# A change to a kernel

A Trainium2 kernel in Tile. Each change is traced through the code before it is run; then its result is given, and at the end why.

## The inputs

The reference program's inputs, by name, type and shape:

~~~text
x: float32 [3125, 256]
src: int32 [53125]
dst: int32 [53125]
edge_type_200: int32 [53125]
edge_weight: float32 [53125]
L0_gnn_Ws: float32 [4, 256, 64]
L0_gnn_bs: float32 [4, 64]
L0_gnn_aw: float32 [4, 129]
L0_gnn_ab: float32 [4]
L0_ffn_gate_w: float32 [256, 16]
L0_ffn_gate_b: float32 [16]
L0_ffn_w1: float32 [16, 256, 512]
L0_ffn_w2: float32 [16, 256, 512]
L0_ffn_w3: float32 [16, 512, 256]
L1_gnn_rel_emb: float32 [200, 256]
L1_gnn_weight_neighbor: float32 [256, 256]
L1_gnn_a: float32 [768, 1]
L1_gnn_W3: float32 [768, 768]
L1_gnn_loop_weight: float32 [256, 256]
L1_gnn_evolve_loop_weight: float32 [256, 256]
L1_ffn_attention_mask: float32 [8, 1, 1, 256]
L1_ffn_wr: float32 [256, 1]
L1_ffn_br: float32 [1]
L1_ffn_w1: float32 [256, 1024]
L1_ffn_b1: float32 [1024]
L1_ffn_w2: float32 [1024, 256]
L1_ffn_b2: float32 [256]
~~~

## The kernel

This version passes the check below. Parts that the changes do not touch are left out, as marked.

~~~python
from contextlib import ExitStack
import concourse.bass as bass
import concourse.tile as tile
from concourse import mybir
from concourse.bass import ds
from concourse._compat import with_exitstack
from concourse.masks import make_identity
F32 = mybir.dt.float32
BF16 = mybir.dt.bfloat16
F16 = mybir.dt.float16
I32 = mybir.dt.int32
AF = mybir.ActivationFunctionType
OP = mybir.AluOpType
AX = mybir.AxisListType
ENG = mybir.EngineType
P = 128
EPS = 1e-5
class _Kernel:
    def __init__(self, ctx, tc, a, out):
        self.ctx, self.tc, self.nc, self.a, self.out = ctx, tc, tc.nc, a, out
        self.N, self.D = a["x"].shape
        self.E = a["src"].shape[0]
        self.NT = -(-self.N // P)
        self.NP = self.NT * P
# ... lines 25 to 27 left out
        self.SC, self.SJ, self.CH = 32, 8, 8
# ... lines 29 to 43 left out
        self.half = self.N // 2
        self.main = ctx.enter_context(tc.tile_pool(name="main", bufs=1))
# ... lines 46 to 49 left out
        self.dram = ctx.enter_context(
            tc.tile_pool(name="dram", bufs=1, space=bass.MemoryType.DRAM)
        )
    def ps_a(self, name):
        return self.psum.tile([P, 1024], F32, tag="A", name=name, bufs=2)
    def ps_b(self, name):
        return self.psum.tile([P, 512], F32, tag="B", name=name, bufs=4)
    def row_bcast(self, dst, src, n, offset=0):
        ap = bass.AP(tensor=src.tensor, offset=src.offset + offset, ap=[[0, P], [1, n]])
        self.nc.sync.dma_start(dst, ap)
# ... lines 60 to 64 left out
        for ins in loads:
# ... lines 66 to 69 left out
        self.ident = c.tile([P, P], F32, name="ident")
        make_identity(nc, self.ident)
        self.ones = c.tile([P, P], F32, name="ones")
        nc.vector.memset(self.ones, 1.0)
        self.before = c.tile([P, P], F32, name="before")
# ... lines 75 to 82 left out
        nc.gpsimd.iota(iota_i, pattern=[[1, 512]], base=0, channel_multiplier=0)
        self.iota = c.tile([P, 512], F32, name="iota")
        nc.vector.tensor_copy(self.iota, iota_i)
        part_i = self.work.tile([P, 1], I32, name="part_i", bufs=1)
        nc.gpsimd.iota(part_i, pattern=[[1, 1]], base=0, channel_multiplier=1)
# ... lines 88 to 91 left out
        self.norow = c.tile([P, 1], F32, name="norow")
# ... lines 93 to 97 left out
        nc, NT = self.nc, self.NT
        self.x = self.main.tile([P, NT, self.D], F32, name="x")
        full = self.N // P
# ... lines 101 to 107 left out
    def layer_norm(self, name):
        xn = self.normed(name)
        self.norm_tiles(xn, 0, self.NT)
        return xn
    def normed(self, name):
        return self.main.tile([P, self.NT, self.D], F32, tag="xn", name=name)
    def norm_tiles(self, xn, t0, t1):
        nc = self.nc
        mv = self.work.tile([P, self.NT, 2], F32, name="ln_mv", bufs=2)
        for t in range(t0, t1):
            st = self.work.tile([P, 6], F32, name="ln_st", bufs=4)
            nc.vector.bn_stats(st, self.x[:, t, :])
            nc.vector.bn_aggr(mv[:, t, :], st)
        rs = self.work.tile([P, self.NT], F32, name="ln_rs", bufs=2)
        nc.scalar.activation(rs[:, t0:t1], mv[:, t0:t1, 1], AF.Sqrt, bias=self.eps)
        nc.vector.reciprocal(rs[:, t0:t1], rs[:, t0:t1])
        for t in range(t0, t1):
            nc.vector.tensor_scalar(
                xn[:, t, :], self.x[:, t, :], mv[:, t, 0:1], rs[:, t : t + 1],
                op0=OP.subtract, op1=OP.mult,
            )
# ... lines 129 to 138 left out
        cum = pool.tile([P, nb, cols], F32, name=f"{name}_cum")
# ... lines 140 to 145 left out
        ps = self.ps_b(f"{name}_ps")
        nc.tensor.matmul(ps[:, :nb], self.before, cnt, start=True, stop=True)
        ps2 = self.ps_b(f"{name}_ps2")
# ... lines 149 to 158 left out
        base = pool.tile([P, nb], F32, name=f"{name}_base")
# ... lines 160 to 175 left out
        rows, rest = divmod(self.E, EC)
# ... lines 177 to 188 left out
    def sort_constants(self, c):
        nc, EC, NT = self.nc, self.EC, self.NT
        NS, C, NK = self.NS, self.SC, self.NK
        def row(name, pattern, n, dt, base=0, mult=0):
# ... lines 193 to 197 left out
        J, KC = self.SJ, NK // self.CH
        with self.tc.tile_pool(name="rows", bufs=1) as rows:
# ... lines 200 to 204 left out
        self.room = c.tile([P, NT], F32, name="room")
        nc.vector.memset(self.room, float(self.tiles[0] * P // self.CH))
        nc.vector.memset(self.room[:, NT - 1 :], float(self.tiles[-1] * P // self.CH))
        self.num_p = num_p.rearrange("p (r j) -> p r j", j=J)
# ... lines 209 to 227 left out
        with self.tc.tile_pool(name=f"{name}_init", bufs=1) as pool:
# ... lines 229 to 238 left out
        with self.tc.tile_pool(name=f"{name}_init", bufs=1) as pool:
# ... lines 240 to 245 left out
    def sort_edges(self, pool, rp, name, seg, other, value, bits, tab, help, roomy):
        nc, tc, EC, NT, MT, OT = self.nc, self.tc, self.EC, self.NT, self.MT, self.OT
        NS, C, NK, CH, J = self.NS, self.SC, self.NK, self.CH, self.SJ
        KC, PT = NK // CH, P // CH
        assert CH == 8 and PT == 16
        V = tab.shape[1] // CH
        st = {}
        def tl(shape, dt, nm, at=rp, **kw):
            return at.tile(shape, dt, name=f"{name}_{nm}", **kw)
        def tmp(dt, nm="tmp"):
            return rp.tile([P, EC], dt, tag="row", name=f"{name}_{nm}", bufs=16 if roomy else 7)
        def load_in():
# ... lines 258 to 275 left out
            if bits:
                for i, (sh, m) in enumerate(((0, 2047), (11, 2047), (22, 1023))):
                    v = tmp(I32)
                    nc.vector.tensor_scalar(
                        v, vi, sh, m, op0=OP.logical_shift_right, op1=OP.bitwise_and
# ... lines 281 to 286 left out
        def places():
# ... lines 288 to 334 left out
            base = small("base")
# ... lines 336 to 341 left out
            pos = tl([P, EC], F32, "pos")
            nc.vector.tensor_scalar(pos, bf, float(NT), 8191.0, op0=OP.is_ge, op1=OP.mult)
            for b in range(NT):
# ... lines 345 to 348 left out
                cum = tmp(F32, "cum")
# ... lines 350 to 393 left out
            at = tl([P, NS, KC], F32, "at")
            for s in range(NS):
                ge = tl([P, KC, 2 * NT], F32, "ge", bufs=2)
# ... lines 397 to 414 left out
            to = tl([P, NS * KC], I32, "to", pool)
# ... lines 416 to 429 left out
            pi = tmp(I32)
# ... lines 431 to 443 left out
        sent = []
        def move(s, mp):
            pp, kp, dig, to = st["pp"], st["kp"], st["dig"], st["to"]
            ps = self.ps_b(f"{name}_mv")
            for j0 in range(0, C, J):
                t0 = s * C + j0
                hp = tl([P, P, J], F16, "hp", mp, bufs=3)
# ... lines 451 to 454 left out
                hk = tl([P, NK, J], F16, "hk", mp, bufs=2)
# ... lines 456 to 482 left out
        def load():
            nb, m = self.KB, MT // self.KB
            st["idx"] = self.main.tile([P, MT], I32, tag="idx", name=f"{name}_idx")
            st["row"] = self.main.tile([P, MT], F32, tag="row", name=f"{name}_row")
            st["val"] = self.main.tile([P, MT], F32, tag="val", name=f"{name}_val")
            wide = [self.dram.tile([MT, P], BF16, name=f"{name}_w{i}") for i in range(1 + (not bits))]
            with tc.tile_pool(name=f"{name}_back", bufs=1) as bp:
                tk = bp.tile([P, nb, P, V], F16, name=f"{name}_tk")
                rows = tab[: MT * PT, :].rearrange("(k a) (e v) -> k (a e) v", a=PT, v=V)
                for i in range(nb):
                    ld = nc.sync.dma_start(tk[:m, i], rows[i * m : (i + 1) * m])
                    for s in sent:
                        tc.add_manual_dep(
                            ld.ins, s.ins.name,
                            mybir.DependencyInfo(
                                mybir.DependencyClass.Sync, mybir.DependencyReason.DATA
                            ),
                            reason="sorted records",
                        )
                def turned(v):
                    pt = self.psum.tile([P, 1024], F16, tag="B", name=f"{name}_pt", bufs=4)
                    for i in range(nb):
                        nc.tensor.transpose(
                            pt[:, i * P : i * P + m], tk[:m, i, :, v], self.ident_h[:m, :m]
                        )
                    return pt[:, : nb * P].rearrange("p (i k) -> p i k", k=P)[:, :, :m]
                def kept(t):
                    return t.rearrange("p (i k) -> p i k", k=m)
                nc.vector.tensor_scalar(
                    kept(st["idx"]), turned(0), float(self.half), None, op0=OP.add
                )
                nc.vector.tensor_scalar(kept(st["row"]), turned(1), -1.0, None, op0=OP.add)
                for i, w in enumerate(wide):
                    wb = bp.tile([P, nb, P], BF16, name=f"{name}_wb{i}")
                    nc.vector.tensor_copy(wb[:m], tk[:m, :, :, 1 + i])
                    nc.sync.dma_start(w.rearrange("(i k) p -> k i p", k=m), wb[:m])
                if bits:
                    d = [bp.tile([P, MT], I32, name=f"{name}_d{v}") for v in range(3)]
                    for v in range(3):
                        nc.vector.tensor_copy(kept(d[v]), turned(2 + v))
                    self.join_bits(st["val"].bitcast(I32), d)
                else:
                    nc.vector.tensor_copy(kept(st["val"]), turned(2))
            st["wide"] = wide
            return st
# ... lines 528 to 549 left out
    def edges_beyond(self, name, st, table, width, near, W, message, sums):
        nc, tc, V, nv = self.nc, self.tc, st["V"], near.shape[2]
        PT = P // self.CH
# ... lines 553 to 559 left out
        with tc.If(more > 0):
            with tc.tile_pool(name=f"{name}_far", bufs=1) as pool:
                def tl(nm, shape, dt=F32):
                    return pool.tile([P] + shape, dt, name=f"{name}_{nm}")
                acc = tl("acc", [self.NB, W])
                nc.vector.memset(acc, 0.0)
                with tc.For_i(0, more) as k:
# ... lines 567 to 580 left out
                    rows = tl("rows", [width])
                    nc.gpsimd.indirect_dma_start(
                        out=rows, out_offset=None, in_=table,
                        in_offset=bass.IndirectOffsetOnAxis(ap=idx[:, 0:1], axis=0),
# ... lines 585 to 610 left out
    def edge_stages(self, pool, st, table, width, into, near, others, messages, W, sums, finish):
# ... lines 612 to 626 left out
        def gather(g, b, k, n, head, last):
            if head:
                now[b] = [spread(i, b) for i in range(len(st["wide"]))]
            rows = pool.tile([P, G, into], F32, name="rows", bufs=3)
            for j in range(n):
                nc.gpsimd.indirect_dma_start(
                    out=rows[:, j, :width], out_offset=None, in_=table,
                    in_offset=bass.IndirectOffsetOnAxis(
# ... lines 635 to 637 left out
            sh = [P, n, P]
# ... lines 639 to 643 left out
            lo = (k - self.first[b]) // 2
# ... lines 645 to 668 left out
        def add(g, b, k, n, head, last, oh, msg):
            if head:
                now["sum"] = sums2[:, b % 2 * 512 : (b % 2 + 1) * 512]
            ps = now["sum"]
# ... lines 673 to 684 left out
    def pipelined(self, stages, fill=()):
        groups, done = self.edge_groups(), {}
        fill = iter(fill)
# ... lines 688 to 696 left out
    def heads_features(self):
        nc, a, NT, D = self.nc, self.a, self.NT, self.D
        H, _, O = a["L0_gnn_Ws"].shape
        self.H, self.O = H, O
        HO, C = H * O, D // P
# ... lines 702 to 712 left out
        with self.tc.tile_pool(name="feat", bufs=2) as pool:
            w = pool.tile([P, C, HO + 2 * H], F32, name="w_feat", bufs=1)
            bias = pool.tile([P, HO + 2 * H], F32, name="b_feat", bufs=1)
# ... lines 716 to 746 left out
    def heads_edges(self, st, fill, done):
        nc, NT, H, O, G, MT = self.nc, self.NT, self.H, self.O, self.GRP, self.MT
        HO, W = H * O, self.W0
# ... lines 750 to 770 left out
        with self.tc.tile_pool(name="edge0", bufs=2) as pool:
# ... lines 772 to 804 left out
    def gate(self, pool):
        nc, a, NT, D = self.nc, self.a, self.NT, self.D
        NE = a["L0_ffn_w1"].shape[0]
        C = D // P
# ... lines 809 to 817 left out
        ends = list(range(5, NT - 4, 5)) + [NT - 2, NT]
        def done(b):
# ... lines 820 to 822 left out
            t0, t1 = ends[i - 1] if i else 0, b + 1
# ... lines 824 to 839 left out
    def experts(self, fill):
        nc, tc, a, NT, D = self.nc, self.tc, self.a, self.NT, self.D
        NE, _, HID = a["L0_ffn_w1"].shape
        C, HC = D // P, HID // P
        RT = (2 * self.NP + NE * (P - 1)) // P
        J = self.SJ
        with tc.tile_pool(name="moe", bufs=2) as pool:
            xtab, pr = self.xtab, self.logits
            ytab = self.dram.tile([P * RT, D], F32, name="ytab")
            sh = [P, NT, NE]
# ... lines 850 to 863 left out
            hot, top = [], []
            tmp = big("tmp")
            for i in range(2):
                v, ix, oh = col(f"top{i}"), col(f"ix{i}"), big(f"hot{i}")
                nc.vector.tensor_reduce(v, pr, AX.X, OP.max)
                nc.vector.tensor_tensor(tmp, pr, wide(v), op=OP.is_lt)
                nc.vector.scalar_tensor_tensor(
                    tmp, tmp, float(NE), ie, op0=OP.mult, op1=OP.add
                )
                nc.vector.tensor_reduce(ix, tmp, AX.X, OP.min)
                nc.vector.tensor_scalar(ix, ix, float(NE - 1), None, op0=OP.min)
                nc.vector.tensor_tensor(oh, ie, wide(ix), op=OP.is_equal)
                if i == 0:
                    nc.vector.scalar_tensor_tensor(
                        pr, oh, -2.0, pr, op0=OP.mult, op1=OP.add
                    )
                hot.append(oh)
                top.append(v)
            gs = col("gs")
            nc.vector.tensor_add(gs, top[0], top[1])
            nc.vector.reciprocal(gs, gs)
            for v in top:
                nc.vector.tensor_mul(v, v, gs)
            both = big("both")
            nc.vector.tensor_add(both, hot[0], hot[1])
            cum, bk = self.ranked(pool, lambda e: both[:, :, e], NE, NT, RT, "moe")
            cumv = cum.rearrange("p e t -> p t e")
            NC = 2 * NT
            ni = pool.tile([P, RT * J], I32, name="num_ri", bufs=1)
            nc.gpsimd.iota(ni, pattern=[[1, RT], [0, J]], base=0, channel_multiplier=0)
            num_r = pool.tile([P, RT, J], F16, name="num_r", bufs=1)
            nc.vector.tensor_copy(num_r.rearrange("p r j -> p (r j)"), ni)
            ti = pool.tile([P, 2, NT], I32, name="tok_i", bufs=1)
            nc.gpsimd.iota(ti, pattern=[[0, 2], [P, NT]], base=0, channel_multiplier=1)
            tok = pool.tile([P, NC], F16, name="tok", bufs=1)
            nc.vector.tensor_scalar(
                tok, ti.rearrange("p i t -> p (i t)"), -float(self.half), None, op0=OP.add
            )
            lo = pool.tile([P, NC], F16, name="lo", bufs=1)
            hi = pool.tile([P, NC], F16, name="hi", bufs=1)
            pi = pool.tile([P, NC], I32, name="place", bufs=1)
            for i in range(2):
                pos = col(f"pos{i}")
                nc.vector.tensor_mul(tmp, hot[i], cumv)
                nc.vector.tensor_reduce(pos, tmp, AX.X, OP.add)
                nc.vector.tensor_copy(pi[:, i * NT : (i + 1) * NT], pos)
            place = [pi[:, i * NT : (i + 1) * NT] for i in range(2)]
            bits = pool.tile([P, NC], I32, name="place_b", bufs=1)
            nc.vector.tensor_scalar(bits, pi, P - 1, None, op0=OP.bitwise_and)
            nc.vector.tensor_copy(lo, bits)
            bits = pool.tile([P, NC], I32, name="place_c", bufs=1)
            nc.vector.tensor_scalar(bits, pi, 7, None, op0=OP.logical_shift_right)
            nc.vector.tensor_copy(hi, bits)
            pw = self.ps_b("ps_who")
            for j0 in range(0, NC, J):
                n = min(J, NC - j0)
                hp = pool.tile([P, P, J], F16, name="who_p")
                nc.vector.tensor_tensor(
                    hp[:, :, :n], self.num_p[:, :, :n],
                    lo[:, None, j0 : j0 + n].to_broadcast([P, P, n]), op=OP.is_equal,
                )
                hk = pool.tile([P, RT, J], F16, name="who_k")
                nc.vector.tensor_tensor(
                    hk[:, :, :n], num_r[:, :, :n],
                    hi[:, None, j0 : j0 + n].to_broadcast([P, RT, n]), op=OP.is_equal,
                )
                nc.vector.tensor_tensor(
                    hk[:, :, :n], hk[:, :, :n],
                    tok[:, None, j0 : j0 + n].to_broadcast([P, RT, n]), op=OP.mult,
                )
                for j in range(n):
                    nc.tensor.matmul(
                        pw[:, :RT], hp[:, :, j], hk[:, :, j],
                        start=(j0 + j == 0), stop=(j0 + j == NC - 1),
                    )
            who = pool.tile([P, RT], I32, name="who", bufs=1)
            nc.vector.tensor_scalar(who, pw[:, :RT], float(self.half), None, op0=OP.add)
            expert = pool.tile([1, RT], I32, name="expert", bufs=1)
            nc.vector.tensor_copy(expert, bk)
            live = {}
            def come(k):
                e = self.load_values(expert[0:1, k : k + 1], ENG.SP, NE - 1)[0]
                w12 = pool.tile([P, 2, C, HID], F32, name="w12", bufs=3)
                for i, w in enumerate(("L0_ffn_w1", "L0_ffn_w2")):
# ... lines 948 to 951 left out
                w3 = pool.tile([P, HC, D], F32, name="w3", bufs=4)
# ... lines 953 to 956 left out
                nc.gpsimd.indirect_dma_start(
                    out=xg, out_offset=None, in_=xtab,
                    in_offset=bass.IndirectOffsetOnAxis(ap=who[:, k : k + 1], axis=0),
                )
                live[k] = w12, w3, self.transposed(xg, D, "x_t", evac=nc.vector.tensor_copy)
            def hidden(k):
                w12, w3, xt = live.pop(k)
                ph = self.ps_a("ps_h")
                for i in range(2):
                    for c in range(C):
                        nc.tensor.matmul(
                            ph[:, i * HID : (i + 1) * HID], xt[:, c, :], w12[:, i, c, :],
                            start=(c == 0), stop=(c == C - 1),
                        )
                hid = pool.tile([P, HID], F32, name="hid")
                nc.scalar.activation(hid, ph[:, :HID], AF.Silu)
                nc.vector.tensor_mul(hid, hid, ph[:, HID : 2 * HID])
                live[k] = w3, hid
            def turned(k):
                w3, hid = live.pop(k)
                live[k] = w3, self.transposed(hid, HID, "h_t")
            def result(k):
                w3, ht = live.pop(k)
                py = self.ps_b("ps_y")
                for c in range(HC):
                    nc.tensor.matmul(
                        py[:, :D], ht[:, c, :], w3[:, c, :], start=(c == 0), stop=(c == HC - 1)
                    )
                y = pool.tile([P, D], F32, name="y")
                nc.vector.tensor_copy(y, py[:, :D])
                nc.scalar.dma_start(ytab[k * P : (k + 1) * P, :], y)
            per = -(-len(fill) // RT)
            come(0)
            for k in range(RT + 1):
# ... lines 991 to 998 left out
                for step in fill[k * per : (k + 1) * per]:
                    step()
            for t in range(NT):
                for i in range(2):
                    yg = pool.tile([P, D], F32, name="yg", bufs=6)
                    nc.gpsimd.indirect_dma_start(
                        out=yg, out_offset=None, in_=ytab,
                        in_offset=bass.IndirectOffsetOnAxis(ap=place[i][:, t : t + 1], axis=0),
                    )
                    nc.vector.scalar_tensor_tensor(
                        self.x[:, t, :], yg, top[i][:, t : t + 1], self.x[:, t, :],
                        op0=OP.mult, op1=OP.add,
                    )
    def relations_features(self):
        nc, a, NT, D = self.nc, self.a, self.NT, self.D
        C = D // P
        R = a["L1_gnn_rel_emb"].shape[0]
        self.R, self.W1 = R, D + 1
        W3 = a["L1_gnn_W3"].shape[0]
        self.table1 = self.dram.tile([self.NP, D + 1], F32, name="table1")
# ... lines 1019 to 1025 left out
        with self.tc.tile_pool(name="rel", bufs=2) as pool:
# ... lines 1027 to 1029 left out
            self.row_bcast(av, a["L1_gnn_a"], W3)
            wv = pool.tile([P, W3 // P], F32, name="wv", bufs=1)
            for c in range(W3 // P):
                nc.vector.scalar_tensor_tensor(
                    w3[:, c, :], w3[:, c, :], 1.0, av, op0=OP.mult, op1=OP.mult,
                    accum_out=wv[:, c : c + 1],
# ... lines 1036 to 1043 left out
            for r0 in range(0, R, P):
# ... lines 1045 to 1047 left out
                pt = self.ps_b("ps_rt")
                for c in range(C):
                    nc.tensor.transpose(
                        pt[:, c * P : c * P + n], re[:n, c * P : (c + 1) * P], self.ident[:n, :n]
                    )
                    nc.vector.tensor_copy(rt[:, c, r0 : r0 + n], pt[:, c * P : c * P + n])
            for r0 in range(0, R, P):
                n = min(P, R - r0)
                pw = self.ps_b("ps_rw")
                for c in range(C):
                    nc.tensor.matmul(
                        pw[:n, :D], rt[:, c, r0 : r0 + n], wx[:, c, :D],
                        start=(c == 0), stop=(c == C - 1),
                    )
                nc.vector.tensor_copy(self.rel_w[:n, r0 // P, :D], pw[:n, :D])
                pc = self.ps_b("ps_rc")
# ... lines 1064 to 1074 left out
            ps = self.ps_b("ps_rs")
            for c in range(C):
                nc.tensor.matmul(
                    ps[:, :R], wv[:, 2 * C + c : 2 * C + c + 1].to_broadcast([P, P]), rt[:, c, :],
                    start=(c == 0), stop=(c == C - 1),
                )
            nc.vector.tensor_copy(self.rel_s, ps[:, :R])
            self.h1 = self.layer_norm("xn2")
            t1v = self.table1.rearrange("(t p) c -> p t c", p=P)
            for t0 in range(0, NT, 5):
                f = pool.tile([P, 5, D + 2], F32, name="f1")
                n = min(5, NT - t0)
                for t in range(t0, t0 + n):
                    xt = self.transposed(self.h1[:, t, :], D, "x_t")
                    pf = self.ps_b("ps_f1")
# ... lines 1090 to 1094 left out
                    nc.vector.tensor_copy(f[:, t - t0, :], pf[:, : D + 2])
                nc.vector.tensor_copy(self.near1[:, t0 : t0 + n, :], f[:, :n, D + 1 :])
                nc.sync.dma_start(t1v[:, t0 : t0 + n, :], f[:, :n, : D + 1])
    def relations_edges(self, st):
        nc, a, NT, D, R, G, MT = self.nc, self.a, self.NT, self.D, self.R, self.GRP, self.MT
        C = D // P
        W, R0 = D + 1 + R, D + 1
        def weight(al, s, t):
            nc.vector.scalar_tensor_tensor(s, s, 0.01, s, op0=OP.mult, op1=OP.max)
# ... lines 1104 to 1106 left out
        def far(pool, rows, near, val, oh):
            msg = pool.tile([P, W], F32, name="far_m1")
            s = pool.tile([P, 3], F32, name="far_s1")
            nc.vector.scalar_tensor_tensor(
                msg[:, R0:], self.iota[:, :R], val, self.rel_s,
                op0=OP.is_equal, op1=OP.mult, accum_out=s[:, 0:1],
            )
            nc.vector.tensor_add(s[:, 0:1], s[:, 0:1], near)
            nc.vector.tensor_add(s[:, 0:1], s[:, 0:1], rows[:, D:])
            weight(s[:, 1:2], s[:, 0:1], s[:, 2:3])
            nc.vector.tensor_scalar(msg[:, R0:], self.iota[:, :R], val, None, op0=OP.is_equal)
            nc.vector.tensor_copy(msg[:, :R0], rows)
            nc.vector.tensor_scalar(oh, oh, s[:, 1:2], None, op0=OP.mult)
            return msg
        self.edges_beyond("s1", st, self.table1, R0, self.near1, W, far, self.sums1)
        with self.tc.tile_pool(name="edge1", bufs=2) as pool:
# ... lines 1123 to 1126 left out
            for i, w in enumerate(("L1_gnn_loop_weight", "L1_gnn_evolve_loop_weight")):
                nc.sync.dma_start(lw[:, :, i, :], a[w].rearrange("(c p) d -> p c d", p=P))
            def messages(k, n, rows, near, oh):
                s = pool.tile([P, 3, G], F32, name="s1")
                nc.vector.tensor_add(s[:, 0, :n], near[:, :n, 0], rows[:, :n, D])
                weight(s[:, 1, :n], s[:, 0, :n], s[:, 2, :n])
                sh = [P, n, R]
                nc.vector.tensor_tensor(
                    rows[:, :n, R0:], self.numbers[:, None, :R].to_broadcast(sh),
                    st["val"][:, k : k + n, None].to_broadcast(sh), op=OP.is_equal,
# ... lines 1137 to 1142 left out
                return ow, rows
            def finish(t, acc):
                pt = self.ps_b("ps_cnt")
                rc = [(r0, min(P, R - r0)) for r0 in range(0, R, P)]
                ct = pool.tile([P, len(rc), P], F32, name="ct")
                for i, (r0, n) in enumerate(rc):
                    nc.tensor.transpose(
                        pt[:n, i * P : (i + 1) * P], acc[:, R0 + r0 : R0 + r0 + n], self.ident
                    )
                    nc.scalar.copy(ct[:n, i, :], pt[:n, i * P : (i + 1) * P])
                pr = self.ps_b("ps_rel")
                for i, (r0, n) in enumerate(rc):
                    nc.tensor.matmul(
                        pr[:, : D + 1], ct[:n, i, :], self.rel_w[:n, i, :],
                        start=(i == 0), stop=(i == len(rc) - 1),
                    )
                ht = self.transposed(self.h1[:, t, :], D, "x_t")
                pw = self.ps_b("ps_loop")
                for c in range(C):
                    nc.tensor.matmul(
                        pw[:, : 2 * D], ht[:, c, :], lw[:, c].rearrange("p i d -> p (i d)"),
                        start=(c == 0), stop=(c == C - 1),
                    )
                xt = self.x[:, t, :]
                v = pool.tile([P, D], F32, name="agg")
                nc.vector.tensor_add(v, acc[:, :D], pr[:, :D])
                nc.vector.scalar_tensor_tensor(xt, v, 0.0, xt, op0=OP.max, op1=OP.add)
                has = pool.tile([P, 2], F32, name="has")
                nc.vector.tensor_scalar(has[:, 0:1], pr[:, D : D + 1], 0.0, None, op0=OP.is_gt)
                nc.vector.tensor_scalar(has[:, 1:2], pr[:, D : D + 1], 0.0, None, op0=OP.is_le)
                for i in range(2):
                    nc.vector.scalar_tensor_tensor(
# ... lines 1175 to 1288 stand in the diff
        nc = self.nc
        self.ones_row = self.main.tile([P, self.EC], F32, name="ones_row")
        nc.vector.memset(self.ones_row, 1.0)
        tab0, tab1 = self.edge_table("s0", 5), self.edge_table("s1", 3)
        tc = self.tc
        with tc.tile_pool(name="sort_c", bufs=1) as consts:
            self.sort_constants(consts)
            with tc.tile_pool(name="sort0", bufs=1) as pool:
                with tc.tile_pool(name="rank0", bufs=1) as rank:
                    ranking, steps, load = self.sort_edges(
                        pool, rank, "s0", a["src"], a["dst"], a["edge_weight"], True, tab0,
                        nc.gpsimd, True,
                    )
                    for _ in ranking:
                        pass
                self.load_x()
                with tc.tile_pool(name="move0", bufs=1) as moves:
                    for step in steps:
                        step(moves)
                self.sums0 = self.zero_sums("sums0", self.D + a["L0_gnn_Ws"].shape[0])
                self.sums1 = self.zero_sums("sums1", self.D + 1 + a["L1_gnn_rel_emb"].shape[0])
            self.heads_features()
            st = load()
            with tc.tile_pool(name="sort1", bufs=1) as pool:
                with tc.tile_pool(name="rank1", bufs=1) as rank:
                    ranking, steps, load = self.sort_edges(
                        pool, rank, "s1", a["dst"], a["src"], a["edge_type_200"], False, tab1,
                        nc.vector, False,
                    )
                    self.heads_edges(st, ranking, self.gate(pool))
# ... lines 1319 to 1326 stand in the diff
_INS = [
    "x", "src", "dst", "edge_type_200", "edge_weight",
    "L0_gnn_Ws", "L0_gnn_bs", "L0_gnn_aw", "L0_gnn_ab",
    "L0_ffn_gate_w", "L0_ffn_gate_b", "L0_ffn_w1", "L0_ffn_w2", "L0_ffn_w3",
    "L1_gnn_rel_emb", "L1_gnn_weight_neighbor", "L1_gnn_a", "L1_gnn_W3",
    "L1_gnn_loop_weight", "L1_gnn_evolve_loop_weight",
    "L1_ffn_wr", "L1_ffn_br", "L1_ffn_w1", "L1_ffn_b1", "L1_ffn_w2", "L1_ffn_b2",
]
_OUTS = [((3125, 256), "float32")]
def kernel(**inputs):
    import numpy as _np
    import concourse.bacc as _bacc
    import concourse.tile as _tile
    from concourse import mybir as _mybir
    from concourse.bass_utils import run_bass_kernel_spmd as _run
    nc = _bacc.Bacc("TRN2", target_bir_lowering=False, num_devices=1)
    arrays, args = {}, {}
    for name in _INS:
        v = _np.ascontiguousarray(inputs[name])
        arrays[f"in_{name}_dram"] = v
        args[name] = nc.dram_tensor(
            f"in_{name}_dram", v.shape, _mybir.dt.from_np(v.dtype), kind="ExternalInput"
        ).ap()
    outs = []
    for i, (shape, dtype) in enumerate(_OUTS):
        dt = _mybir.dt.from_np(_np.dtype(dtype))
        outs.append(nc.dram_tensor(f"out_{i}_dram", shape, dt, kind="ExternalOutput").ap())
# ... lines 1354 to 1358 left out
~~~

## The check

Each version is built for the chip and then run in the instruction-level simulator with its race detector on. The run must end, and the outputs must be finite and agree with the reference within bounds. A version can fail by a data race, a semaphore race, a deadlock, NaN or inf, wrong values, a read of memory that it has not written, or a refusal by the build. The simulator fills memory that was never written with NaN and refuses most reads of bytes that still belong to an earlier tile. Tile gives a tile its slot at its first write; tiles of one tag take their slots in the order in which the code first writes them, while other ready work may be reordered; a deadlock over slots is found when the kernel is built. The race detector takes semaphore waits and drains, with what follows from them, as order. Queue order serves between TensorE's matmuls and transposes, except in the row-tile case below; on another engine it does not order a compute instruction's write after an earlier compute instruction's read, whatever the distance. It also counts as data races, when nothing orders them, two engines on one PSUM bank and 32-partition quadrant, reads included; two matmuls from different row tiles of one tiling mode into one bank and quadrant; and two Pool instructions in which different Q7 cores both read or both write the same 16 partitions, the cores being counted from each operand's start partition. A wait on an engine's compute instruction covers its earlier compute instructions. Most reads of SBUF or PSUM bytes last written under another tensor's name are refused, padding included.

## Change 1, to the kernel above

~~~diff
--- before.py
+++ after.py
@@ -1175,114 +1175,275 @@
                         xt, pw[:, i * D : (i + 1) * D], has[:, i : i + 1], xt,
                         op0=OP.mult, op1=OP.add,
                     )
+                self.route(t)
             others = [(self.pcols[:, 1 + i : 2 + i], self.rel_p[:, i]) for i in range(-(-R // P))]
             self.pipelined(self.edge_stages(
                 pool, st, self.table1, R0, W, near, others, messages, W, self.sums1, finish
             ))
+    def router(self, pool):
+        nc, tc, a, N, NT, D = self.nc, self.tc, self.a, self.N, self.NT, self.D
+        HID = a["L1_ffn_w1"].shape[1]
+        C, HC, J = D // P, HID // P, self.SJ
+        w1 = pool.tile([P, C, HID], F32, name="w1")
+        nc.sync.dma_start(w1, a["L1_ffn_w1"].rearrange("(c p) h -> p c h", p=P))
+        w2 = pool.tile([P, HC, D], F32, name="w2")
+        nc.sync.dma_start(w2, a["L1_ffn_w2"].rearrange("(c p) d -> p c d", p=P))
+        b2 = pool.tile([P, D], F32, name="b2")
+        self.row_bcast(b2, a["L1_ffn_b2"], D)
+        wr = pool.tile([P, D], F32, name="wr")
+        self.row_bcast(wr, a["L1_ffn_wr"], D)
+        br = pool.tile([P, 1], F32, name="br")
+        self.row_bcast(br, a["L1_ffn_br"], 1)
+        b1r = pool.tile([HC, P], F32, name="b1r")
+        nc.sync.dma_start(b1r, a["L1_ffn_b1"].rearrange("(c p) -> c p", p=P))
+        pb = self.ps_b("ps_b1")
+        nc.tensor.transpose(pb[:, :HC], b1r, self.ident[:HC, :HC])
+        b1 = pool.tile([P, HC], F32, name="b1")
+        nc.vector.tensor_copy(b1, pb[:, :HC])
+        self.ffn_w = w1, w2, b1, b2
+        self.wc = wc = pool.tile([P, NT], F32, name="wc")
+        self.ztab = self.dram.tile([self.NP, 2 * D + 1], F32, name="ztab")
+        zv = self.ztab.rearrange("(t p) c -> p t c", p=P)
+        self.kept = []
+        z = self.h1
+        ends = list(range(4, NT - 4, 4)) + [NT - 3, NT]
+        full = N // P
+        def route(b):
+            if b + 1 not in ends:
+                return
+            i = ends.index(b + 1)
+            t0, t1 = ends[i - 1] if i else 0, b + 1
+            self.norm_tiles(z, t0, t1)
+            for t in range(t0, t1):
+                junk = pool.tile([P, D], F32, name="junk", bufs=2)
+                nc.vector.scalar_tensor_tensor(
+                    junk, z[:, t, :], 1.0, wr, op0=OP.mult, op1=OP.mult,
+                    accum_out=wc[:, t : t + 1],
+                )
+            nc.vector.tensor_scalar(wc[:, t0:t1], wc[:, t0:t1], br, None, op0=OP.add)
+            nc.sync.dma_start(zv[:, t0:t1, :D], z[:, t0:t1, :])
+            nc.sync.dma_start(zv[:, t0:t1, 2 * D], wc[:, t0:t1])
+            nc.vector.tensor_add(
+                self.x[:, t0:t1, :], self.x[:, t0:t1, :], z[:, t0:t1, :]
+            )
+            nc.sync.dma_start(zv[:, t0:t1, D : 2 * D], self.x[:, t0:t1, :])
+            e = min(t1, full)
+            self.kept.append(nc.sync.dma_start(
+                self.out[t0 * P : e * P, :].rearrange("(t p) d -> p t d", p=P),
+                self.x[:, t0:e, :],
+            ))
+            if e < t1:
+                self.kept.append(
+                    nc.sync.dma_start(self.out[e * P :, :], self.x[: N - e * P, e, :])
+                )
+        self.route = route
+    def chosen(self, pool, kk):
+        nc, NT, J, wc = self.nc, self.NT, self.SJ, self.wc
+        KT = -(-kk // P)
+        def tl(nm, shape, dt=F32, **kw):
+            return pool.tile([P] + shape, dt, name=nm, **kw)
+        ji, jf = tl("dig_i", [16], I32), tl("dig_f", [16])
+        nc.gpsimd.iota(ji, pattern=[[1, 16]], base=0, channel_multiplier=0)
+        nc.vector.tensor_copy(jf, ji)
+        one = tl("one_i", [1], I32)
+        nc.vector.memset(one, 1)
+        top = tl("top_i", [1], I32)
+        nc.vector.tensor_scalar(top, one, 31, None, op0=OP.logical_shift_left)
+        def number(nm, d):
+            n = d.shape[1]
+            m = tl(nm, [n], I32)
+            nc.vector.tensor_scalar(m, d, 8, -1, op0=OP.is_lt, op1=OP.mult)
+            nc.vector.tensor_tensor(m, m, top.to_broadcast([P, n]), op=OP.bitwise_or)
+            nc.vector.scalar_tensor_tensor(
+                m, d, 28, m, op0=OP.logical_shift_left, op1=OP.bitwise_xor
+            )
+            return m
+        nc.vector.scalar_tensor_tensor(
+            wc[:, NT - 1 :], self.norow, -3.4028235e38, wc[:, NT - 1 :], op0=OP.mult, op1=OP.add
+        )
+        at = None
+        sh = [P, 16, NT]
+        for r in range(8):
+            shift = 28 - 4 * r
+            if r == 0:
+                low = number("low0", ji)
+            else:
+                low = tl("low", [16], I32, bufs=2)
+                nc.vector.scalar_tensor_tensor(
+                    low, ji, shift, at.to_broadcast([P, 16]),
+                    op0=OP.logical_shift_left, op1=OP.bitwise_xor,
+                )
+            ge = tl("ge", [16, NT], bufs=2)
+            nc.vector.tensor_tensor(
+                ge, wc[:, None, :].to_broadcast(sh),
+                low.bitcast(F32)[:, :, None].to_broadcast(sh), op=OP.is_ge,
+            )
+            n = tl("ge_n", [16], bufs=2)
+            nc.vector.tensor_reduce(n, ge, AX.X, OP.add)
+            ps = self.ps_b("ps_ge")
+            nc.tensor.matmul(ps[:, :16], self.ones, n, start=True, stop=True)
+            ok = tl("ge_ok", [16], bufs=2)
+            nc.vector.scalar_tensor_tensor(
+                ok, ps[:, :16], float(kk), jf, op0=OP.is_ge, op1=OP.mult
+            )
+            d = tl("ge_d", [1], I32, bufs=2)
+            nc.vector.tensor_reduce(d, ok, AX.X, OP.max)
+            if r == 0:
+                at = number("at0", d)
+            else:
+                to = tl("at", [1], I32, bufs=2)
+                nc.vector.scalar_tensor_tensor(
+                    to, d, shift, at, op0=OP.logical_shift_left, op1=OP.bitwise_xor
+                )
+                at = to
+        least = at.bitcast(F32)
+        both = tl("both", [2, NT])
+        nc.vector.tensor_scalar(both[:, 0, :], wc, least, None, op0=OP.is_equal)
+        nc.vector.tensor_scalar(both[:, 1, :], wc, least, None, op0=OP.is_gt)
+        ps = self.ps_b("ps_eq")
+        nc.tensor.matmul(
+            ps[:, : 2 * NT], self.ones, both.rearrange("p i t -> p (i t)"), start=True, stop=True
+        )
+        ps2 = self.ps_b("ps_eq2")
+        nc.tensor.matmul(ps2[:, :NT], self.before, both[:, 0, :], start=True, stop=True)
+        cum, room = tl("eq_cum", [NT]), tl("eq_room", [1])
+        nc.vector.tensor_tensor_scan(
+            cum, self.ones_row[:, :NT], ps[:, :NT], 0.0, op0=OP.mult, op1=OP.add
+        )
+        nc.vector.tensor_sub(cum, cum, ps[:, :NT])
+        nc.vector.tensor_reduce(room, ps[:, NT : 2 * NT], AX.X, OP.add)
+        nc.vector.tensor_scalar(room, room, -1.0, float(kk), op0=OP.mult, op1=OP.add)
+        nc.vector.tensor_add(cum, cum, ps2[:, :NT])
+        sel = tl("sel", [NT])
+        nc.vector.scalar_tensor_tensor(
+            sel, cum, room, both[:, 0, :], op0=OP.is_lt, op1=OP.mult
+        )
+        nc.vector.tensor_add(sel, sel, both[:, 1, :])
+        nc.vector.tensor_tensor_scan(
+            cum, self.ones_row[:, :NT], sel, 0.0, op0=OP.mult, op1=OP.add
+        )
+        ps = self.ps_b("ps_sel")
+        nc.tensor.matmul(ps[:, 0:1], self.before, cum[:, NT - 1 :], start=True, stop=True)
+        pos = tl("pos", [NT])
+        nc.vector.tensor_scalar(pos, cum, ps[:, 0:1], 8191.0, op0=OP.add, op1=OP.subtract)
+        pi = tl("pos_i", [NT], I32)
+        nc.vector.tensor_mul(pos, pos, sel)
+        nc.vector.tensor_scalar(pi, pos, 8190.0, None, op0=OP.add)
+        lo, hi = tl("pos_lo", [NT], F16), tl("pos_hi", [NT], F16)
+        for t, v, s, op in ((lo, "a", P - 1, OP.bitwise_and), (hi, "b", 7, OP.logical_shift_right)):
+            bits = tl(f"pos_{v}", [NT], I32)
+            nc.vector.tensor_scalar(bits, pi, s, None, op0=op)
+            nc.vector.tensor_copy(t, bits)
+        num_p, tok = self.numbers_16
+        pw = self.ps_b("ps_whom")
+        for j0 in range(0, NT, J):
+            n = min(J, NT - j0)
+            hp = tl("whom_p", [P, J], F16, bufs=2)
+            nc.vector.tensor_tensor(
+                hp[:, :, :n], num_p[:, :, :n], lo[:, None, j0 : j0 + n].to_broadcast([P, P, n]),
+                op=OP.is_equal,
+            )
+            hk = tl("whom_k", [KT, J], F16, bufs=2)
+            nc.vector.tensor_tensor(
+                hk[:, :, :n], num_p[:, :KT, :n],
+                hi[:, None, j0 : j0 + n].to_broadcast([P, KT, n]), op=OP.is_equal,
+            )
+            nc.vector.tensor_tensor(
+                hk[:, :, :n], hk[:, :, :n],
+                tok[:, None, j0 : j0 + n].to_broadcast([P, KT, n]), op=OP.mult,
+            )
+            for j in range(n):
+                nc.tensor.matmul(
+                    pw[:, :KT], hp[:, :, j], hk[:, :, j],
+                    start=(j0 + j == 0), stop=(j0 + j == NT - 1),
+                )
+        whom = tl("whom", [KT], I32)
+        nc.vector.tensor_scalar(whom, pw[:, :KT], float(self.half), None, op0=OP.add)
+        return whom
+    def numbers_of_16(self, pool):
+        nc, NT, J = self.nc, self.NT, self.SJ
+        i = pool.tile([P, P * J], I32, name="num_i")
+        nc.gpsimd.iota(i, pattern=[[1, P], [0, J]], base=0, channel_multiplier=0)
+        num = pool.tile([P, P, J], F16, name="num_16")
+        nc.vector.tensor_copy(num.rearrange("p r j -> p (r j)"), i)
+        i = pool.tile([P, NT], I32, name="tok_i")
+        nc.gpsimd.iota(i, pattern=[[P, NT]], base=0, channel_multiplier=1)
+        tok = pool.tile([P, NT], F16, name="tok_16")
+        nc.vector.tensor_scalar(tok, i, -float(self.half), None, op0=OP.add)
+        self.numbers_16 = num, tok
     def depths(self):
-        nc, a, N, NT, D = self.nc, self.a, self.N, self.NT, self.D
+        nc, tc, a, N, NT, D = self.nc, self.tc, self.a, self.N, self.NT, self.D
         HID = a["L1_ffn_w1"].shape[1]
         C, HC = D // P, HID // P
         kk = max(1, int(0.5 * N))
         kk = kk - 1 if kk > 1 else 1
-        with self.tc.tile_pool(name="ffn", bufs=2) as pool:
-            w1 = pool.tile([P, C, HID], F32, name="w1", bufs=1)
-            nc.sync.dma_start(w1, a["L1_ffn_w1"].rearrange("(c p) h -> p c h", p=P))
-            w2 = pool.tile([P, HC, D], F32, name="w2", bufs=1)
-            nc.sync.dma_start(w2, a["L1_ffn_w2"].rearrange("(c p) d -> p c d", p=P))
-            b2 = pool.tile([P, D], F32, name="b2", bufs=1)
-            self.row_bcast(b2, a["L1_ffn_b2"], D)
-            wr = pool.tile([P, D], F32, name="wr", bufs=1)
-            self.row_bcast(wr, a["L1_ffn_wr"], D)
-            br = pool.tile([P, 1], F32, name="br", bufs=1)
-            self.row_bcast(br, a["L1_ffn_br"], 1)
-            b1r = pool.tile([HC, P], F32, name="b1r", bufs=1)
-            nc.sync.dma_start(b1r, a["L1_ffn_b1"].rearrange("(c p) -> c p", p=P))
-            pb = self.ps_b("ps_b1")
-            nc.tensor.transpose(pb[:, :HC], b1r, self.ident[:HC, :HC])
-            b1 = pool.tile([P, HC], F32, name="b1", bufs=1)
-            nc.vector.tensor_copy(b1, pb[:, :HC])
-            z = self.layer_norm("xn3")
-            wc = pool.tile([P, NT], F32, name="wc", bufs=1)
-            for t in range(NT):
-                junk = pool.tile([P, D], F32, name="junk")
-                nc.vector.scalar_tensor_tensor(
-                    junk, z[:, t, :], 1.0, wr, op0=OP.mult, op1=OP.mult,
-                    accum_out=wc[:, t : t + 1],
-                )
-            nc.vector.tensor_scalar(wc, wc, br, None, op0=OP.add)
-            wrow = pool.tile([P, NT * P], F32, name="wrow", bufs=1)
-            for t in range(0, NT, 4):
-                n = min(4, NT - t)
-                pw = self.ps_b("ps_row")
-                for i in range(n):
-                    nc.tensor.transpose(
-                        pw[:, i * P : (i + 1) * P],
-                        wc[:, t + i : t + i + 1].to_broadcast([P, P]), self.ident,
-                    )
-                nc.scalar.copy(wrow[:, t * P : (t + n) * P], pw[:, : n * P])
-            after = pool.tile([P, P], F32, name="after", bufs=1)
-            nc.gpsimd.affine_select(
-                out=after, in_=self.ones, compare_op=OP.is_ge, fill=0.0, base=-1,
-                pattern=[[-1, P]], channel_multiplier=1,
-            )
-            rank = pool.tile([P, NT, 4], F32, name="rank", bufs=1)
-            nc.vector.memset(rank, 0.0)
-            for t in range(NT):
-                w = wc[:, t : t + 1]
-                lo, hi = t * P, min(N, (t + 1) * P)
-                for i, (s, e, op) in enumerate(((0, lo, OP.is_ge), (lo, N, OP.is_gt))):
-                    if e > s:
-                        cmp = pool.tile([P, N], mybir.dt.bfloat16, name="cmp")
-                        nc.vector.tensor_scalar(
-                            cmp[:, s:e], wrow[:, s:e], w, None, op0=op, op1=OP.add,
-                            accum_out=rank[:, t, i : i + 1],
+        KT = -(-kk // P)
+        w1, w2, b1, b2 = self.ffn_w
+        with self.tc.tile_pool(name="whom", bufs=1) as pool:
+            self.numbers_of_16(pool)
+            whom = self.chosen(pool, kk)
+            with self.tc.tile_pool(name="ffn", bufs=2) as pool:
+                rows, sent = {}, []
+                for t in range(KT):
+                    rows[t] = pool.tile([P, 2 * D + 1], F32, name="zx", bufs=KT)
+                    nc.gpsimd.indirect_dma_start(
+                        out=rows[t], out_offset=None, in_=self.ztab,
+                        in_offset=bass.IndirectOffsetOnAxis(ap=whom[:, t : t + 1], axis=0),
+                    )
+                for t0 in range(0, KT, 4):
+                    nt = min(4, KT - t0)
+                    n = min(nt * P, kk - t0 * P)
+                    zt = pool.tile([P, C, 512], F32, name="zt4")
+                    for c in range(C):
+                        pz = self.ps_b("ps_z")
+                        for i in range(nt):
+                            nc.tensor.transpose(
+                                pz[:, i * P : (i + 1) * P], rows[t0 + i][:, c * P : (c + 1) * P],
+                                self.ident,
+                            )
+                        nc.scalar.copy(zt[:, c, : nt * P], pz[:, : nt * P])
+                    h = pool.tile([P, HC, 512], F32, name="h4")
+                    for f in range(HC):
+                        ph = self.ps_b("ps_hid")
+                        for c in range(C):
+                            nc.tensor.matmul(
+                                ph[:, :n], w1[:, c, f * P : (f + 1) * P], zt[:, c, :n],
+                                start=(c == 0), stop=(c == C - 1),
+                            )
+                        nc.scalar.activation(
+                            h[:, f, :n], ph[:, :n], AF.Gelu_apprx_tanh, bias=b1[:, f : f + 1]
                         )
-                eq = pool.tile([P, P], F32, name="eq")
-                nc.vector.scalar_tensor_tensor(
-                    eq[:, : hi - lo], wrow[:, lo:hi], w, after[:, : hi - lo],
-                    op0=OP.is_equal, op1=OP.mult, accum_out=rank[:, t, 2:3],
-                )
-            cf = pool.tile([P, NT], F32, name="cf", bufs=1)
-            nc.vector.tensor_reduce(cf, rank, AX.X, OP.add)
-            nc.vector.scalar_tensor_tensor(cf, cf, float(kk), wc, op0=OP.is_lt, op1=OP.mult)
-            for t0 in range(0, NT, 4):
-                nt = min(4, NT - t0)
-                zt = pool.tile([P, C, 512], F32, name="zt4")
-                for c in range(C):
-                    pz = self.ps_b("ps_z")
                     for i in range(nt):
-                        nc.tensor.transpose(
-                            pz[:, i * P : (i + 1) * P], z[:, t0 + i, c * P : (c + 1) * P], self.ident
+                        t = t0 + i
+                        m = min(P, kk - t * P)
+                        py = self.ps_b("ps_out")
+                        for f in range(HC):
+                            nc.tensor.matmul(
+                                py[:m, :D], h[:, f, i * P : i * P + m], w2[:, f, :],
+                                start=(f == 0), stop=(f == HC - 1),
+                            )
+                        o = pool.tile([P, D], F32, name="o", bufs=3)
+                        nc.vector.tensor_add(o[:m], py[:m, :D], b2[:m])
+                        nc.vector.scalar_tensor_tensor(
+                            o[:m], o[:m], rows[t][:m, 2 * D :], rows[t][:m, D : 2 * D],
+                            op0=OP.mult, op1=OP.add,
                         )
-                    nc.scalar.copy(zt[:, c, : nt * P], pz[:, : nt * P])
-                h = pool.tile([P, HC, 512], F32, name="h4")
-                for f in range(HC):
-                    ph = self.ps_b("ps_hid")
-                    for c in range(C):
-                        nc.tensor.matmul(
-                            ph[:, : nt * P], w1[:, c, f * P : (f + 1) * P], zt[:, c, : nt * P],
-                            start=(c == 0), stop=(c == C - 1),
+                        d = nc.gpsimd.indirect_dma_start(
+                            out=self.out, in_=o[:m], in_offset=None,
+                            out_offset=bass.IndirectOffsetOnAxis(ap=whom[:m, t : t + 1], axis=0),
                         )
-                    nc.scalar.activation(
-                        h[:, f, : nt * P], ph[:, : nt * P], AF.Gelu_apprx_tanh, bias=b1[:, f : f + 1]
-                    )
-                for i in range(nt):
-                    t = t0 + i
-                    py = self.ps_b("ps_out")
-                    for f in range(HC):
-                        nc.tensor.matmul(
-                            py[:, :D], h[:, f, i * P : (i + 1) * P], w2[:, f, :],
-                            start=(f == 0), stop=(f == HC - 1),
-                        )
-                    o = pool.tile([P, D], F32, name="o", bufs=3)
-                    nc.vector.tensor_add(o, py[:, :D], b2)
-                    nc.vector.scalar_tensor_tensor(
-                        o, o, cf[:, t : t + 1], z[:, t, :], op0=OP.mult, op1=OP.add
-                    )
-                    nc.vector.tensor_add(o, o, self.x[:, t, :])
-                    n = min(P, N - t * P)
-                    nc.sync.dma_start(self.out[t * P : t * P + n, :], o[:n, :])
+                        for s in self.kept:
+                            tc.add_manual_dep(
+                                d.ins, s.ins.name,
+                                mybir.DependencyInfo(
+                                    mybir.DependencyClass.Sync, mybir.DependencyReason.DATA
+                                ),
+                                reason="rows that are replaced",
+                            )
+                        if sent:
+                            tc.declare_no_dep(d.ins, group="out_sent", reason="other nodes")
+                        tc.add_to_no_dep_group("out_sent", d.ins)
+                        sent.append(d)
     def run(self):
         a = self.a
         self.constants()
@@ -1319,8 +1480,10 @@
                 with tc.tile_pool(name="move1", bufs=1) as moves:
                     self.experts([lambda f=f: f(moves) for f in steps])
         self.relations_features()
-        self.relations_edges(load())
-        self.depths()
+        with self.tc.tile_pool(name="route", bufs=1) as pool:
+            self.router(pool)
+            self.relations_edges(load())
+            self.depths()
 @with_exitstack
 def kernel_body(ctx: ExitStack, tc: tile.TileContext, a: dict, out: bass.AP):
     _Kernel(ctx, tc, a, out).run()
~~~

### Trace

1. The diff, in order.
- `finish` gains `self.route(t)` as its last line.
- `router` is new: it loads w1, w2, b2, wr, br, b1 into pool "route" and makes `wc` [128, 25] and DRAM `ztab` [3200, 513]. Its inner `route(b)` normalises finished tiles into `self.h1`, scores them, and writes `ztab` and `out`.
- `chosen` is new: a radix search over `wc`, tie handling, positions, then `whom` [128, KT] by fp16 matmuls in PSUM tag B.
- `numbers_of_16` is new: `num_16` and `tok_16`.
- `depths` loses the layer norm, `wrow`, `after`, `rank`, `cmp`, `eq` and `cf`. It now gathers `ztab` rows, runs the FFN on chosen rows only and scatters into `out`.
- `run` opens pool "route" around router, edges and depths.

2. Sizes. N=3125 and D=256 give NT=25, NP=3200 and half=1562. `kk` = 1562-1 = 1561, KT=13, and the last tile has 1561-1536 = 25 rows.

3. Batches in `route`. `range(4, 21, 4)` gives 4, 8, 12, 16, 20, then 22 and 25. The trips are tiles 0-3, ..., 16-19, 20-21, 22-24. On the last, `full`=24, so `e`=24: `out` rows 2816..3071 come from tiles 22-23, then `out[3072:]` takes `self.x[:53, 24, :]`. Rows 0..3124 are each written once. This closes on the arithmetic.

4. Does `z = self.h1` destroy data still needed? The printed reader in the edge phase is `self.transposed(self.h1[:, t, :], D, "x_t")` in `finish(t)`, and `self.route(t)` comes after it. The gathered table is `table1`, already copied out through `f`, and `near1` is separate. The call order of `finish` is in omitted lines. If blocks finish in ascending order, every tile of t0:t1 has had its read issued, and Tile tracks the write after it. `xt` of those tiles has also received both loop terms.

5. Are the `ztab` bytes all written? Columns :D come from `z`, D:2D from `x` after `x += z`, and 2D from `wc`, for all 128 partitions of all 25 tiles. Padding rows come from x's padding, whose fill is in omitted lines; the old version normalised the same rows. `wc` is altered for padding only later, and the DMA's read precedes that write in program order, so Tile holds it. Every gather reads the whole table as tracked source, hence follows the writes.

6. `number` by hand. `(d<8)*-1` gives -1 or 0; OR with 0x80000000 gives 0xFFFFFFFF or 0x80000000; XOR with d<<28 follows. d=1: 0xEFFFFFFF; d=7: 0x8FFFFFFF; d=8: 0; d=15: 0x70000000. These ascend as floats. d=0 is 0xFFFFFFFF, a NaN pattern. Does it do harm? It is a written int32 value read as F32 by `is_ge`, whose result is 0 or 1. Whatever that count, `ok` for digit 0 is multiplied by `jf`=0, so the maximum cannot change. Only a check on operand bit patterns could object; the stated check concerns NaN turning up, so a little risk stays.

7. Later digits. For a negative `at` the low bits are ones, and XOR with d<<24 shrinks the magnitude as d grows; for a positive one it adds bits. Both ascend. Digit 0 leaves `at` unchanged, whose count already reached kk. After eight rounds `at` is the largest threshold with at least 1561 values. Positive prefixes reach exponent all-ones only if the scores are that large. The shift and XOR operate on I32 tiles; the Trainium skill on raw-bit mode says logical operations are exact there and immediates are raw patterns.

8. Slots in the search. `low`, `ge`, `ge_n`, `ge_ok`, `ge_d` and `at` have two. Round 3's `to` reuses round 1's slot, last read in round 2 for `low` and `to`. `at0` and `low0` have their own tags. `ps_ge` rotates over four B slots and each is read once, right after its matmul. No cycle of slots.

9. Ties. `both[:,0]` is equality, `both[:,1]` greater. `cum` is the exclusive prefix over tiles of equal counts, plus equal ones in earlier partitions if `before` is strict (its construction is omitted; the name and its use in ranking fit). `room` = 1561 minus the greater count. `cum < room` picks lower node numbers first, like the removed rank. Exactly 1561 are selected. Each vector instruction has one PSUM tensor input: the scan has SBUF ones and PSUM `ps`, and each subtraction one PSUM side. Within the PSUM rule.

10. Positions. Selected: (cum + ps - 8191)*1 + 8190 = cum + ps - 1, from 0 to 1560. Others: 8190, so lo=126 and hi=63, which matches none of `num_p[:, :13]`. `tok` spans -1562..1637, exact in F16. Slots 1561..1663 get 0, so `whom`=1562, a valid row for the gather. The matmul chain starts at j0+j=0 and stops at 24. All of `pw[:, :13]` is written.

11. FFN loop. t0=0: nt=4, n=512. t0=8: min(512, 537)=512. t0=12: nt=1, n=min(128, 25)=25. In the last trip `zt` is filled to 128 columns and read to 25; `h[:, f, :25]` is written and read by `i * P : i * P + m` with m=25. No unwritten column is read. `rows` has 13 slots, 13*2052 = 26,676 bytes a partition, so no early reuse.

12. Values. `o = (py + b2)*wc + (x + z)`, the old expression on chosen rows. Unchosen rows keep `x + z` from `kept`, since the old `cf` was 0 there.

13. Do scatters race with `kept`? Seven main writes and one tail write are DMAs. Each scatter gets `add_manual_dep(d.ins, s.ins.name, ... Sync)` for every one, with arguments ordered as in `load`, where the dependent comes first. The Trainium skill on DMA says only the completion semaphore orders dependent DMAs; a Sync edge asks for that wait. Scatters among themselves are exempted by the group "out_sent", but their rows are distinct by step 10, and `whom[:m]` cuts off filler slots. Writes of these DMAs to distinct rows of `out` need no order. `o` is still guarded by its own tile tracking.

14. Operand legality. Are the 4-byte writes to `zv[:, t0:t1, 2 * D]` acceptable? The skill counts such strided runs as one descriptor per element, slow but valid; at most 512 here. Whether the builder demands a permission for this is not settled by printed lines. `d` is I32 from a max reduction, not an accumulation. Iotas run on SBUF from partition 0.

15. Space. "route" now overlaps "edge1" with w1, w2, b2, wr and junk; parts of "edge1" are not printed, so no total can be formed. The sort pools are closed by then. The removed `wrow` and two `cmp` slots free 12,800 + 12,500 bytes in the FFN phase. No overflow shows.

16. Weighing. No printed line yields a fault. Residual risks are the NaN pattern in `low0`, the element-wise DMA, and space during the edges. The riskiest new access is the scatter into `out`, closed by the Sync edges to each of `self.kept` and the unique positions. The forecast is a pass.

Verdict before the run: it passes the check (chance of passing: 71 in 100).

### Result

The version produced NaN or inf.

~~~text
NonfiniteError: low0_17297 has 3200 nan elements, 6.25%
~~~

## Trying a fix

Step 6 found this fault. In the message, `low0` has 3200 NaN elements, which is 128 x 25: digit 0's pattern 0xFFFFFFFF broadcast over `wc`. The 6.25% is one digit of 16. Digit 0 needs a finite bound before `is_ge` reads it.

~~~diff
--- before.py
+++ after.py
@@ -1268,4 +1268,5 @@
             if r == 0:
                 low = number("low0", ji)
+                nc.vector.memset(low[:, 0:1], 0)
             else:
                 low = tl("low", [16], I32, bufs=2)
~~~

Digit 0 of `low0` becomes 0.0, and its count is still multiplied by `jf` = 0, so the chosen digit is unchanged. `at0` takes digit 0 only if fewer than 1561 scores reach about -1.6e29, which ordinary scores exclude. Later bounds stay finite. The memset adds no tile. What remains is that everything after this first comparison, the gathers, the FFN and the scatters with their declared groups, has not yet run. Chance of passing: 79 in 100.

The patched version passed the check.

The run confirms that with column 0 of `low0` at 0.0 the check passes as a whole; the patched version was not run on a chip. The patch takes the NaN out of the operand, but for ordinary scores the digit chosen in each round is the same with or without it. It therefore quiets the check and does not change what the kernel computes. It gives up no part of the change. "Later bounds stay finite" needs a limit: a threshold of 2^127 or more would still give inf or NaN in `low`. `number("at0", d)` would still return NaN bits if `d` were 0.

## Why change 1 failed

The rule comes from the check and its message: a NaN in a float operand that a comparison reads stops the run, whether or not it reaches an output. Before the change no printed line built bounds for a comparison from bits: the removed `rank` code compared `wrow` with scores from `wc`, which are computed floats.

On a chip the NaN would likely do no harm, since column 0 is counted apart and any 0-or-1 outcome is multiplied by zero.

The trace in hindsight. Step 6 went wrong in its weighing. It had the NaN pattern, then wrote "Only a check on operand bit patterns could object; the stated check concerns NaN turning up, so a little risk stays." It assumed that only a NaN that alters the result counts. The check lists NaN or inf as a failure in its own right, beside the finite outputs it asks for. The bits do not depend on the input scores, so the NaN is read on every run and every schedule. Step 16 then ranked it a residual risk beside space, although a certain NaN should have outranked every possible fault. Its sentence "No printed line yields a fault" is false for the same reason.

Step 6's harm argument, digit 0 times `jf` = 0, holds; the patched version rests on it. The counts in steps 2, 3, 10, 11 and 15 recount correctly, and the passing run shows no second fault.

To carry over. Where integer bit patterns are built and then bitcast to float for a comparison, list every constant pattern for NaN and inf; under this check a NaN operand fails the run even when its result is multiplied by zero.
